# Transformer layer: mixing attention, cross attention, top-k routed mixture of experts

A Trainium2 kernel in raw Bass, and a series of changes to it. Each change is traced through the code, then its result is given.

The first large block walks over the batches as a pipeline: jobs named in `TIMETABLE` share two PSUM work banks, and each step works on the next, the current and the previous batch. The tensor engine does the products, the scalar and vector engines empty the banks, GpSimd helps with elementwise work, and the sync stream issues most DMAs. For each batch the router leaves a weight matrix in `weight`, which `keep_weight` stores four times in the DRAM tensor `router`. A second block runs 32 experts, two per loop trip, on the merged tokens and stores four partial outputs per expert in `o_parts`. A final block works on four slots of `fin`, `pick_now` and `o_in`, multiplies, adds and stores to `out`; counting semaphores order the engines.

## The inputs

The reference program's inputs, by name, type and shape:

~~~text
x: float32 [16, 224, 512]
ctx_512: float32 [16, 750, 256]
L0_attn_Wq: float32 [512, 512]
L0_attn_Wk: float32 [512, 512]
L0_attn_Wo: float32 [512, 512]
L0_attn_U_b: float32 [512, 128]
L0_attn_V_b: float32 [512, 128]
L0_attn_W_b: float32 [512, 128]
L0_attn_bias_b: float32 [512]
L0_attn_U_t: float32 [512, 128]
L0_attn_V_t: float32 [512, 128]
L0_attn_W_t: float32 [512, 128]
L0_attn_X_t: float32 [512, 128]
L0_attn_bias_t: float32 [512]
L0_attn_alpha: float32 []
L0_xattn_Wq: float32 [512, 512]
L0_xattn_Wkv: float32 [1024, 256]
L0_xattn_Wo: float32 [512, 512]
L0_ffn_gate_w: float32 [32, 512]
L0_ffn_gate_b: float32 [32]
L0_ffn_w1: float32 [32, 513, 2048]
L0_ffn_w2: float32 [32, 2049, 512]
~~~

## The kernel

This version passes the check below. Parts that the changes do not touch are left out, as marked.

~~~python
from contextlib import ExitStack
import concourse.bass as bass
from concourse import mybir
F32 = mybir.dt.float32
F32R = mybir.dt.float32r
ALU = mybir.AluOpType
ACT = mybir.ActivationFunctionType
AX = mybir.AxisListType
P = 128
BANK = 512
TOPK = 8
EPS = 1e-5
NEG = -3.0e38
TIMETABLE = (
    [(0, s, j) for s, j in ((1, "v4"), (2, "v5"), (3, "q3"), (4, "k3.0"), (5, "k3.1"),
                            (6, "xt0"), (7, "xt1"), (9, "pa"), (11, "out0"), (13, "out1"),
                            (14, "pc"), (15, "pz"))]
    + [(1, s, j) for s, j in ((2, "mix0"), (3, "mix1"), (4, "ct0"), (5, "ct1"), (6, "ct2"),
                              (7, "ct3"), (8, "yt0"), (9, "yt1"), (11, "q0"), (12, "k0.0"),
                              (13, "k0.1"))]
    + [(2, s, j) for s, j in ((0, "rt0"), (1, "rt1"), (3, "gate"), (8, "q1"), (10, "k1.0"),
                              (11, "k1.1"), (13, "wt0"), (14, "wt1"))]
# ... lines 23 to 25 left out
NEXT = {"xt0", "xt1", "pa", "pc", "pz", "mix0", "mix1", "yt0", "yt1", "ct0", "ct1", "ct2", "ct3",
        "q0", "k0.0", "k0.1", "q1", "k1.0", "k1.1", "q2", "k2.0", "k2.1", "v0", "v1", "v2", "v3"}
PAST = {"out0", "out1", "rt0", "rt1", "gate", "wt0", "wt1", "merge", "mt"}
ORDER = [j for _, _, j in TIMETABLE]
STEPS = 16
UNIT_AT = 1
PV_AT = {6: 0, 10: 1}
LAST_PV_AT = 1
SUM_AT = {6: 0, 10: 1, 14: 2}
TURN_AT = 11
ROWS_AT = 13
LATE_AT = 2
MAXIMA = ((2, 2, 1, 0, 1, 2, 2, 2, 2, 1, 1), (1, 2, 0, 0, 2, 2, 2, 2, 2, 2, 1),
          (2, 2, 1, 0, 1, 1, 2, 2, 2, 1, 2), (1, 2, 2, 0, 1, 2, 1, 2, 2, 2, 1))
def maxima_at(kt, s):
    done = sum(MAXIMA[kt][:s])
    return range(done, done + sum(MAXIMA[kt][s:s + 1]))
def build(nc, x, ctx_in, aWq, aWk, aWo, U_b, V_b, W_b, bias_b, U_t, V_t, W_t, X_t, bias_t, alpha,
          xWq, xWkv, xWo, gate_w, gate_b, w1, w2, out):
    B, T, D = x.shape
    _, S, DC = ctx_in.shape
    R = V_b.shape[1]
    E, _, H = w1.shape
    NH = 16
    HD = D // NH
    SCALE = float(HD) ** -0.5
    KD, KC = D // P, DC // P
    TT = T // 2
    SK = 125
    NK = S // SK
    SC = (0, 376, S)
    G = KD
    LAST = B - 1
    assert T == 224 and NK * SK == S and R == P and G == 4 and 4 * HD == P and E == 32
    PRO = ["xt0", "xt1", "pa", "pc", "pz", "ct0", "ct1", "ct2", "ct3", "mix0", "mix1", "v0", "v1",
           "yt0", "yt1", "q0", "k0.0", "k0.1", "q1", "k1.0", "k1.1", "q2", "k2.0", "k2.1", "v2", "v3"]
    assert set(PRO) == NEXT and PRO[-2:] == ORDER[-2:]
    SEQ = {"pro": PRO, "first": [j for j in ORDER if j not in PAST], "mid": ORDER,
           "last": [j for j in ORDER if j not in NEXT], "tail": [j for j in ORDER if j in PAST]}
    N_PRO, N_FIRST, N_MID = len(PRO), len(SEQ["first"]), len(ORDER)
    BASE = {"pro": 0, "first": N_PRO, "mid": N_PRO + N_FIRST - N_MID,
# ... lines 67 to 69 left out
    def place(job, kind):
        return BASE[kind] + SEQ[kind].index(job)
    def number(job, kind, b):
        n = place(job, kind)
        return b * N_MID + n if kind == "mid" else n
    def batch_of(job, kind, b):
        return b + 1 if job in NEXT else b - 1 if job in PAST else b
    def before(job, kind, b):
        n = SEQ[kind].index(job)
        if n >= 2:
            p = SEQ[kind][n - 2]
            return p, batch_of(p, kind, b)
        if kind == "pro":
            return None
        if kind == "tail":
            p = SEQ["last"][n - 2]
            return p, batch_of(p, "last", b - 1)
        return PRO[n - 2], b
    es = ExitStack()
    with es:
        def sem(name):
            return es.enter_context(nc.semaphore(name))
        def sb(stack, name, shape, dt=F32):
            return stack.enter_context(nc.sbuf_tensor(name, shape, dt))
        bank = [es.enter_context(nc.psum_tensor(f"bank{i}", [P, BANK], F32)) for i in range(8)]
        router = nc.dram_tensor("router", [B, 4, E, T], F32).ap()
        o_parts = nc.dram_tensor("o_parts", [B, 4, E, D], F32).ap()
        ident = sb(es, "ident", [P, P])
        merged_T = sb(es, "merged_T", [P, KD, E, B])
        b1_rows = sb(es, "b1_rows", [P, 4, P])
        b1_loaded = sem("b1_loaded")
        SLOTS = 8
        D1, H1 = KD * P, H
        HC = H // BANK
        HT = BANK // P
        chunk_in = [sem(f"chunk_in{i}") for i in range(SLOTS)]
        ones = sb(es, "ones", [P, T])
        halves = sb(es, "halves", [P, 2])
        eps_tile = sb(es, "eps_tile", [P, 2])
        relay = sb(es, "relay", [1, 8])
        bias_row = sb(es, "bias_row", [TT, D])
        wo_T = sb(es, "wo_T", [P, KD, D])
        gate_T = sb(es, "gate_T", [P, KD, E])
        gate_bias = sb(es, "gate_bias", [E, 1])
        home = ExitStack()
        filled = [0]
# ... lines 116 to 151 left out
        with ExitStack() as st:
# ... lines 153 to 176 left out
            loads = [("xq", n_xq[:], rows(xWq)), ("ao", n_ao[:], rows(aWo)),
# ... lines 178 to 185 left out
                     ("bt", bcol[:, 1, :], bias_t.rearrange("(k p) -> p k", p=P)),
                     ("al", al[:], alpha.to_broadcast((P, 1)))]
            loaded = {name: sem(f"loaded_{name}") for name, _, _ in loads}
            flips = []
# ... lines 190 to 199 left out
            NF = len(flips)
            N_SETUP = NF + 1 + 2 * KD + 2 + 1
            with nc.Block() as block:
                @block.sync
                def _(sp):
                    for name, dst, src in loads:
                        with nc.allow_non_contiguous_dma("bias columns"):
                            sp.dma_start(dst, src).then_inc(loaded[name], 16)
                    sp.dma_start(x_in[:], x[0, :, :].rearrange("(t p) d -> p t d", p=TT)
                                 ).then_inc(x_loaded, 16)
                    sp.dma_start(ctx_nat[:], ctx_in[0, :, :].rearrange("(k p) d -> p k d", p=SK)
                                 ).then_inc(ctx_loaded, 16)
                    for name in ("gb", "xt"):
                        sp.wait_ge(loaded[name], 16)
                @block.gpsimd
                def _(pool):
                    nc.gpsimd.memset(ident[:], 0.0).then_inc(s_iz, 1)
                    pool.wait_ge(s_iz, 1)
                    nc.gpsimd.affine_select(out=ident[:], in_=ident[:], compare_op=ALU.not_equal,
                                            fill=1.0, base=0, pattern=[[-1, P]],
                                            channel_multiplier=1).then_inc(s_id, 1)
                    nc.gpsimd.memset(halves[:], -0.5)
                    nc.gpsimd.memset(eps_tile[:], EPS)
                    nc.gpsimd.memset(relay[:], 0.0)
# ... lines 224 to 272 left out
                def _(act):
                    n = 0
                    for group in flips:
                        act.wait_ge(s_full, n + 1)
                        nc.scalar.copy(group[0][1], bank[n % 8][:]).then_inc(s_out, 1)
                        n += 1
                    act.wait_ge(s_full, n + 1)
                    nc.scalar.copy(gate_T[:].rearrange("p k e -> p (k e)"),
                                   bank[n % 8][:, 0:KD * E]).then_inc(s_out, 1)
                    n += 1
                    for dst in (in_q, in_k):
                        for m in range(KD):
                            act.wait_ge(s_full, n + 1)
                            nc.scalar.copy(dst[:, m, :], bank[n % 8][:, 0:2 * R]).then_inc(s_out, 1)
                            n += 1
                    act.wait_ge(s_full, n + 1)
                    nc.scalar.copy(mix_out[:, 0, :], bank[n % 8][:]).then_inc(s_out, 1)
                    n += 1
                    act.wait_ge(s_full, n + 1)
                    act.wait_ge(loaded["al"], 16)
                    nc.scalar.mul(mix_out[:, 1, :], bank[n % 8][:], al[:, 0:1]).then_inc(s_out, 1)
                    n += 1
                    act.wait_ge(s_full, n + 1)
                    nc.scalar.copy(bias_row[:], bank[n % 8][0:TT, :]).then_inc(s_out, 1)
                @block.vector
                def _(dve):
                    nc.vector.memset(ones[:], 1.0).then_inc(s_one, 1)
                    dve.wait_ge(s_one, 1)
                    nc.vector.tensor_tensor_scan(inv_count[:], ones[:], ones[:], 0.0, ALU.mult,
                                                 ALU.add).then_inc(s_cnt, 1)
                    dve.wait_ge(s_cnt, 1)
                    nc.vector.reciprocal(inv_count[:], inv_count[:]).then_inc(s_cnt, 1)
                    for name in ("bb", "bt", "al"):
                        dve.wait_ge(loaded[name], 16)
                    nc.vector.tensor_scalar(bmix[:], bcol[:, 1, :], al[:, 0:1], None,
                                            ALU.mult).then_inc(s_bias, 1)
                    dve.wait_ge(s_bias, 1)
                    nc.vector.tensor_tensor(bmix[:], bmix[:], bcol[:, 0, :],
                                            ALU.add).then_inc(s_bias, 1)
                    dve.wait_ge(s_bias, 2)
                    nc.vector.tensor_copy(bwide[:], bmix[:].unsqueeze(2).to_broadcast([P, KD, TT])
                                          ).then_inc(s_bias, 1)
        def load_chunk(sp, e, q, slot):
            if q < 2:
                src = w1[bass.ds(e, 1), q * 2 * P:(q + 1) * 2 * P, :].rearrange(
                    "o (k p) n -> p (o k) n", p=P)
                dst = ring[:, slot, :].rearrange("p (k n) -> p k n", k=2)
                sp.dma_start(dst, src).then_inc(chunk_in[slot], 16)
                return
            t0 = (q - 2) * 2
            src = w2[bass.ds(e, 1), 0:H1, :].rearrange(
                "o (c t p) n -> p (o c) t n", t=HT, p=P)[:, :, t0:t0 + 2, :]
            dst = ring[:, slot, :].rearrange("p (c t n) -> p c t n", c=HC, t=2)
            for c in range(HC):
                sp.dma_start(dst[:, c], src[:, c]).then_inc(chunk_in[slot], 16)
# ... lines 328 to 363 left out
        inv_sum = sb(lay, "inv_sum", [E, 1])
        weight = sb(lay, "weight", [P, T])
        expo = weight[0:E, :]
        weight_T = sb(lay, "weight_T", [TT, 2, E])
        merged = sb(lay, "merged", [P, D])
# ... lines 369 to 415 left out
        weight_ready = sem("weight_ready")
        router_stored = sem("router_stored")
        constants = sem("constants")
        OUT = {"xt0": (xt_ready, 2, 0), "xt1": (xt_ready, 2, 1), "pa": (scanned, 3, 0),
# ... lines 420 to 431 left out
        def wait_out(eng, job, b):
            s, per, i = OUT[job]
            eng.wait_ge(s, b * per + (i + 1))
        def group_before(b, kt):
            return (kt - 1, b + 1) if kt else (G - 1, b)
        def isint(b):
            return isinstance(b, int)
        def jobs_at(kind, kt, s):
            return [j for g, st_, j in TIMETABLE if (g, st_) == (kt, s) and j in SEQ[kind]]
        def bank_of(job, kind):
            return bank[place(job, kind) % 2]
# ... lines 443 to 450 left out
        def chunk(c):
            return slice(SC[c], SC[c + 1])
        def batches(eng, step):
            step("pro", -1)
            step("first", 0)
            with eng.Fori(1, LAST) as b:
                step("mid", b)
            step("last", LAST)
            step("tail", LAST + 1)
        with nc.Block() as block:
            @block.sync
            def _(sp):
                def value(x):
                    return x if isint(x) else sp.snap(x)
                def load_x(b):
                    b = value(b)
                    sp.wait_ge(x1_ready, b * 2)
                    sp.dma_start(x_in[:], x[b, :, :].rearrange("(t p) d -> p t d", p=TT)
                                 if isint(b) else x[bass.ds(b, 1), :, :].rearrange(
                                     "o (t p) d -> p (o t) d", p=TT)).then_inc(x_loaded, 16)
                def load_ctx(b):
                    b = value(b)
                    sp.wait_ge(ctx_ready, b * 4)
                    sp.dma_start(ctx_nat[:], ctx_in[b, :, :].rearrange("(k p) d -> p k d", p=SK)
                                 if isint(b) else ctx_in[bass.ds(b, 1), :, :].rearrange(
                                     "o (k p) d -> p (o k) d", p=SK)).then_inc(ctx_loaded, 16)
                def stack(b, kt):
                    slot = kt
                    q_count = value(b * 4 + (kt + 1))
                    k_count = value(b * 8 + 2 * (kt + 1))
                    sp.wait_ge(q_ready, q_count)
                    for j in range(4):
                        src = slice(j * HD, (j + 1) * HD)
                        for r, part in enumerate((q_hi, q_hi, q_lo)):
                            sp.dma_start(q_st[slot][r * HD:(r + 1) * HD, j, :].bitcast(F32),
                                         part[src, :].bitcast(F32)).then_inc(q_stacked[slot], 16)
                    sp.wait_ge(k_ready, k_count)
                    for j in range(4):
                        src = slice(j * HD, (j + 1) * HD)
                        for r, part in enumerate((k_hi, k_lo, k_hi)):
                            sp.dma_start(k_st[slot][r * HD:(r + 1) * HD, j, :].bitcast(F32),
                                         part[src, :].bitcast(F32)).then_inc(k_stacked[slot], 16)
                def store(b):
                    sp.wait_ge(x2_ready, b * 2 + 2)
                    dst = out[b, :, :].rearrange("(t p) d -> p t d", p=TT) if isint(b) else \
                        out[bass.ds(b, 1), :, :].rearrange("o (t p) d -> p (o t) d", p=TT)
                    sp.dma_start(dst, x2[:]).then_inc(x2_stored, 16)
                def keep_weight(b):
                    sp.wait_ge(weight_ready, b + 1)
                    for q in range(4):
                        sp.dma_start(router[bass.ds(b, 1), q, :, :].rearrange("o e t -> e (o t)"),
                                     weight[0:E, :]).then_inc(router_stored, 16)
                def first_weights(slots):
                    for slot in slots:
                        load_chunk(sp, slot // 4, slot % 4, slot)
                def expert_biases():
                    QB = HC * HT
                    per = P // QB
                    for e in range(E):
                        r = e % per * QB
                        sp.dma_start(b1_rows[r:r + QB, e // per, :],
                                     w1[e, D1, :].rearrange("(q n) -> q n", n=P)
                                     ).then_inc(b1_loaded, 16)
                def step(kind, b):
                    if kind == "pro":
                        stack(0, 0)
                        stack(0, 1)
                        stack(0, 2)
                        return
                    if kind == "tail":
                        sp.wait_ge(scores_ready, (LAST * 4 + 3) * 12 + 1)
                        first_weights([6])
# ... lines 523 to 536 left out
                        if kt == 0 and kind != "last":
                            load_ctx(b + 1)
                        if kt == 3 and kind != "first":
                            keep_weight(b - 1)
                        if kind == "last" and kt == 1:
                            expert_biases()
                            sp.wait_ge(x1_ready, 2 * B)
                            first_weights([0])
                            sp.wait_ge(v_ready, NK * B)
                            sp.wait_ge(q_ready, 4 * B)
                            sp.wait_ge(k_ready, 8 * B)
                            first_weights([1, 2])
                            sp.wait_ge(q_stacked[3], 192 * B)
                            sp.wait_ge(k_stacked[3], 192 * B)
                            first_weights([3])
                        if kind == "last" and kt >= 2:
                            sp.wait_ge(scores_ready, (LAST * 4 + kt - 1) * 12)
                            first_weights([2 + kt])
                batches(sp, step)
                sp.wait_ge(x2_stored, 16 * B)
                sp.wait_ge(router_stored, 64 * B)
            @block.gpsimd
            def _(pool):
                def fill_constants():
                    pool.drain()
                    nc.gpsimd.memset(weight[:], 0.0).then_inc(constants, 1)
                    nc.gpsimd.memset(merged[:], 0.0).then_inc(constants, 1)
                    pool.wait_ge(constants, 2)
                    for i in range(G):
                        nc.gpsimd.memset(k_st[i][3 * HD:3 * HD + 2, :, :].bitcast(F32), 1.0
                                         ).then_inc(constants, 1)
                    pool.wait_ge(constants, 6)
                def root(which, n):
                    pool.drain()
                    pool.wait_ge(agg_done, n * 2 + 2)
                    nc.gpsimd.tensor_tensor(rstd[:, which, :], mean_var[:, which, :, 1],
                                            eps_tile[0:TT, :], ALU.add).then_inc(eps_done, 1)
                    pool.wait_ge(eps_done, n + 1)
                    nc.gpsimd.tensor_tensor(rstd[:, which, :], rstd[:, which, :],
                                            halves[0:TT, :], ALU.pow).then_inc(rstd_done, 1)
                def bias(b):
                    pool.drain()
                    pool.wait_ge(xh_ready, b * 4 + 2)
                    nc.gpsimd.tensor_tensor(x_in[:], x_in[:],
                                            bias_row[:].unsqueeze(1).to_broadcast([TT, 2, D]),
                                            ALU.add).then_inc(x_bias_ready, 1)
                def keep(b):
                    pool.drain()
# ... lines 585 to 587 left out
                    nc.gpsimd.tensor_tensor(
                        x1_kept[:], x1[:], ones[0:TT, 0:1].unsqueeze(2).to_broadcast([TT, 2, D]),
                        ALU.mult).then_inc(x1_kept_ready, 1)
                def sum_keys(b, kt, c):
# ... lines 592 to 595 left out
                    if c == 0:
                        if not (isint(b) and b == 0 and kt == 0):
                            pool.wait_ge(den_done, b * 4 + kt)
                        nc.gpsimd.tensor_tensor(psum_keys[:], lo, hi, ALU.add
                                                ).then_inc(keys_summed, 1)
                        return
                    pool.wait_ge(keys_summed, (b * 4 + kt) * 3 + c)
                    nc.gpsimd.tensor_tensor(psum_keys[:], psum_keys[:], lo, ALU.add
                                            ).then_inc(pool_chain, 1)
                    pool.wait_ge(pool_chain, (b * 4 + kt) * 2 + c)
                    nc.gpsimd.tensor_tensor(psum_keys[:], psum_keys[:], hi, ALU.add
                                            ).then_inc(keys_summed, 1)
                def step(kind, b):
# ... lines 609 to 633 left out
            def _(act):
# ... lines 635 to 662 left out
                                       ).then_inc(k_hi_ready, 1)
                    elif job[0] == "v":
                        act.wait_ge(work_full, full)
                        nc.scalar.copy(v[:, i, :], ps[0:SK, :]).then_inc(s, 1)
                    elif job == "gate":
                        act.wait_ge(work_full, full)
                        nc.scalar.activation(logits[:], ps[0:E, 0:T], ACT.Identity,
                                             bias=gate_bias[:, 0:1]).then_inc(s, 1)
                    elif job[:2] == "wt":
                        act.wait_ge(work_full, full)
                        nc.scalar.copy(weight_T[:, i, :], ps[0:TT, 0:E]).then_inc(s, 1)
                    elif job == "merge":
                        if isint(bb) or kind == "mid":
                            act.wait_ge(constants, 4)
                        act.wait_ge(work_full, full)
                        nc.scalar.copy(merged[0:E, :], ps[0:E, :]).then_inc(s, 1)
                def router_exp(b):
                    if isint(b) and b == 0:
                        act.wait_ge(constants, 4)
                    else:
                        act.wait_ge(router_stored, b * 64)
                    act.wait_ge(neg_ready, b + 1)
                    nc.scalar.activation(expo[:], logits[:], ACT.Exp, bias=neg_top[:, 0:1],
                                         accum_out=expo_sum[:]).then_inc(expo_ready, 1)
                def exp(b, kt, u):
                    c, j = u // 4, u % 4
                    n = 3 * kt + c
                    if not (isint(b) and b == 0 and n < 2):
                        act.wait_ge(pv_done, b * 12 + (n - 1))
                        act.wait_ge(keys_summed, b * 12 + (n - 1))
                    act.wait_ge(scores_ready, (b * 4 + kt) * 12 + (u + 1))
                    nc.scalar.activation(probs[n % 2][:, j, :], bank[5 + u % 2][0:SK, 0:2 * T],
                                         ACT.Exp, scale=SCALE).then_inc(probs_ready, 1)
                def stack_max(b, kt):
                    slot = kt
                    act.wait_ge(max_ready, b * 4 + (kt + 1))
                    for r, part in enumerate((max_hi, max_lo)):
                        row = 3 * HD + r
                        act.dma_start(q_st[slot][row:row + 1, :, :].rearrange(
                            "o j (t n) -> o (j t) n", t=2).bitcast(F32), part[:, :].bitcast(F32)
                                     ).then_inc(max_stacked[slot], 16)
# ... lines 704 to 726 left out
            def _(dve):
# ... lines 728 to 765 left out
                def fill(job, kind, b):
# ... lines 767 to 770 left out
                    if job == "pa":
                        dve.wait_ge(work_full, full)
                        nc.vector.tensor_tensor(
                            a_mix[:], ps[:, 0:2 * T].rearrange("p (g n) -> p g n", g=2),
                            inv_count[:].unsqueeze(1).to_broadcast([P, 2, T]), ALU.mult
                        ).then_inc(s, 1)
                    elif job == "pc":
                        dve.wait_ge(work_full, full)
                        nc.vector.tensor_tensor_scan(c_mix[:, 0, :], ones[:], ps[:, 0:T], 0.0,
                                                     ALU.mult, ALU.add).then_inc(mixed, 1)
                        nc.vector.tensor_tensor_scan(c_mix[:, 1, :], ones[:], ps[:, T:2 * T], 0.0,
                                                     ALU.mult, ALU.add).then_inc(s, 1)
                    elif job == "pz":
                        dve.wait_ge(work_full, full)
                        nc.vector.tensor_tensor_scan(z_mix[:], ones[:], ps[:, 0:T], 0.0,
                                                     ALU.mult, ALU.add).then_inc(s, 1)
                        dve.wait_ge(scanned, bb * 3 + 2)
                        dve.wait_ge(mixed, bb * 4 + 1)
# ... lines 789 to 796 left out
                    elif job[:3] == "mix":
# ... lines 798 to 802 left out
                        nc.vector.tensor_tensor(x1[:, i, :], ps[0:TT, :], x_in[:, i, :],
                                                ALU.add).then_inc(s, 1)
                    elif job[0] == "q":
                        dve.wait_ge(work_full, full)
# ... lines 807 to 816 left out
                    elif job[:3] == "out":
# ... lines 818 to 822 left out
                        nc.vector.tensor_tensor(x2[:, i, :], ps[0:TT, :], x1_kept[:, i, :],
                                                ALU.add).then_inc(s, 1)
                    elif job == "mt":
                        dve.wait_ge(work_full, full)
                        nc.vector.tensor_copy(
                            merged_T[:, :, :, bass.ds(bb, 1)],
                            ps[:].rearrange("p (k e o) -> p k e o", k=KD, o=1)[:, :, 0:E, :]
                        ).then_inc(s, 1)
# ... lines 831 to 842 left out
                def router_weight(b):
                    dve.wait_ge(expo_ready, b + 1)
                    nc.vector.reciprocal(inv_sum[:], expo_sum[:]).then_inc(router_chain, 1)
                    dve.wait_ge(router_chain, b * 3 + 3)
                    nc.vector.scalar_tensor_tensor(out=weight[0:E, :], in0=expo[:], scalar=inv_sum[:, 0:1],
                                                   in1=chosen[:], op0=ALU.mult, op1=ALU.mult
                                                   ).then_inc(weight_ready, 1)
# ... lines 850 to 950 left out
            def _(pe):
                def fill(job, kind, b):
# ... lines 953 to 1023 left out
                    elif job[:2] == "wt":
                        pe.wait_ge(weight_ready, bb + 1)
                        last = nc.tensor.transpose(ps[0:TT, 0:P], weight[:, i * TT:(i + 1) * TT],
                                                   ident[:])
                    elif job == "merge":
# ... lines 1029 to 1039 left out
                def scores(b, kt, n):
# ... lines 1041 to 1049 left out
                    nc.tensor.matmul(bank[2 + n % 3][0:TT, 0:SC[c + 1] - SC[c]],
                                     q_st[slot][0:3 * HD, j, t * TT:(t + 1) * TT],
                                     k_st[slot][0:3 * HD, j, chunk(c)],
                                     start=True, stop=True).then_inc(s_full1, 1)
                def turn_max(b, kt):
                    pe.wait_ge(q_max_ready, b * 4 + (kt + 1))
                    nc.tensor.transpose(bank[2][0:8, 0:TT], q_max[:], ident[0:TT, 0:TT]
                                        ).then_inc(s_full1, 1)
                def scores_T(b, kt, u):
# ... lines 1059 to 1067 left out
                    for kk in range(2):
                        k = 2 * c + kk
                        last = nc.tensor.matmul(bank[5 + u % 2][0:SK, kk * T:(kk + 1) * T],
                                                k_st[slot][:, j, k * SK:(k + 1) * SK],
                                                q_st[slot][:, j, :], start=True, stop=True)
                    last.then_inc(scores_ready, 1)
                def values(b, kt, c):
# ... lines 1075 to 1090 left out
                def denominators(b, kt):
                    pe.wait_ge(keys_summed, (b * 4 + kt) * 3 + 3)
                    for j in range(4):
                        last = nc.tensor.matmul(bank[7][j * HD:(j + 1) * HD, T:2 * T],
                                                ones[0:SK, 0:HD], psum_keys[:, j, :],
                                                start=True, stop=True)
                    last.then_inc(den_done, 1)
                def last_values(kind, b, kt):
# ... lines 1099 to 1147 left out
        WAYS = 4
        fin = [sb(es, f"fin{i}", [TT, 2, D]) for i in range(WAYS)]
        o_in = [sb(es, f"o_in{i}", [P, D]) for i in range(WAYS)]
        pick_now = [sb(es, f"pick_now{i}", [P, T]) for i in range(WAYS)]
        b1_flipped = sem("b1_flipped")
        b1_ready = sem("b1_ready")
# ... lines 1154 to 1163 left out
        o_stored = [sem(f"o_stored{i}") for i in range(2)]
        fin_loaded = [sem(f"fin_loaded{i}") for i in range(WAYS)]
        scat_full = sem("scat_full")
        fin_ready = sem("fin_ready")
        fin_stored = [sem(f"fin_stored{i}") for i in range(WAYS)]
        NB1 = E * HC * HT // P
        def load_tokens(sp, b, slot):
            sp.dma_start(fin[slot][:], out[bass.ds(b, 1), :, :].rearrange(
                "o (t p) d -> p (o t) d", p=TT)).then_inc(fin_loaded[slot], 16)
            sp.dma_start(pick_now[slot][:], router[bass.ds(b, 1), :, :, :].rearrange(
                "o c e t -> (o c e) t")).then_inc(fin_loaded[slot], 16)
        with nc.Block() as block:
            @block.sync
            def _(sp):
                def weights(i, e2, first):
                    e = i * 2 + e2
                    for q in range(4) if not first else ():
                        slot = e2 * 4 + q
                        if q < 2:
                            sp.wait_ge(h_full, i * 2 + (e2 - 1))
                        else:
                            sp.wait_ge(o_full, i * 2 + (e2 - 1))
                        load_chunk(sp, e, q, slot)
                    if not first:
                        sp.wait_ge(o_out, i * 2 + (e2 - 1))
                    else:
                        sp.wait_ge(cleared, 2)
                    sp.dma_start(b2_wide[0:B, e2, :],
                                 w2[bass.ds(e, 1), H1, :].to_broadcast([B, D])
                                 ).then_inc(b2_loaded[e2], 16)
                weights(0, 0, True)
                weights(0, 1, True)
                with sp.Fori(1, E // 2) as i:
                    weights(i, 0, False)
                    weights(i, 1, False)
                for slot in range(WAYS):
                    load_tokens(sp, slot, slot)
            @block.gpsimd
            def _(pool):
                nc.gpsimd.memset(b2_wide[:], 0.0).then_inc(cleared, 1)
                nc.gpsimd.memset(tok[:], 0.0).then_inc(cleared, 1)
                def keep_parts(i, e2):
                    e = i * 2 + e2
                    pool.wait_ge(o_out, i * 2 + (e2 + 1))
                    for c in range(4):
                        pool.dma_start(o_parts[:, c, bass.ds(e, 1), :].rearrange(
                            "b o n -> b (o n)"), o_sb[c * 32:c * 32 + B, e2, :]
                        ).then_inc(o_stored[e2], 16)
                with pool.Fori(0, E // 2) as i:
                    keep_parts(i, 0)
                    keep_parts(i, 1)
                for e2 in range(2):
                    pool.wait_ge(o_stored[e2], 32 * E)
            @block.scalar
            def _(act):
                def hidden(i, e2, first):
                    e = i * 2 + e2
                    act.wait_ge(h_full, e + 1)
                    if not first:
                        act.wait_ge(ht_full, e - 1)
                    nc.scalar.copy(hid[:, e2, :], bank[e2][:]).then_inc(h_out, 1)
                    act.wait_ge(ht_biased, e + 1)
                    if not first:
                        act.wait_ge(o_full, e - 1)
                    nc.scalar.activation(hid_T[:, e2].rearrange("p t m -> p (t m)"),
                                         bank[2 + e2][:], ACT.Gelu).then_inc(ht_ready, 1)
                hidden(0, 0, True)
                hidden(0, 1, True)
                with act.Fori(1, E // 2) as i:
                    hidden(i, 0, False)
                    hidden(i, 1, False)
            @block.vector
            def _(dve):
                dve.wait_ge(b1_flipped, 1)
                nc.vector.tensor_copy(b1_T[:].rearrange("p e c t -> p (e c t)"), bank[4][:]
                                      ).then_inc(b1_ready, 1)
                dve.wait_ge(cleared, 2)
                def take(i, e2, first):
                    e = i * 2 + e2
                    if not first:
                        dve.wait_ge(h_full, e - 1)
                    nc.vector.tensor_copy(tok[:, e2, :, 0:B],
                                          merged_T[:, :, bass.ds(e, 1), :].rearrange(
                                              "p k o b -> p (k o) b")).then_inc(tok_ready, 1)
                def add_biases(i, e2, first):
                    e = i * 2 + e2
                    dve.wait_ge(ht_full, e + 1)
                    if first and e2 == 0:
                        dve.wait_ge(b1_ready, 1)
                    for t in range(HT):
                        ps = bank[2 + e2][:, t * P:(t + 1) * P].rearrange("p (c m) -> p c m", c=HC)
                        last = nc.vector.tensor_tensor(
                            ps, ps, b1_T[:, bass.ds(e, 1), :, t].rearrange(
                                "p o c -> p (o c)").unsqueeze(2).to_broadcast([P, HC, 32]),
                            ALU.add)
                    last.then_inc(ht_biased, 1)
                def part_out(i, e2, first):
                    e = i * 2 + e2
                    dve.wait_ge(o_full, e + 1)
                    dve.wait_ge(b2_loaded[e2], i * 16 + 16)
                    if not first:
                        dve.wait_ge(o_stored[e2], i * 64)
                    nc.vector.tensor_tensor(o_sb[:, e2, :], bank[5 + e2][:], b2_wide[:, e2, :],
                                            ALU.add).then_inc(o_out, 1)
                def pair(i, first):
                    for e2 in range(2):
                        take(i, e2, first)
                        add_biases(i, e2, first)
                        part_out(i, e2, first)
                pair(0, True)
                with dve.Fori(1, E // 2) as i:
                    pair(i, False)
            @block.tensor
            def _(pe):
                pe.wait_ge(b1_loaded, 16 * E)
                for g in range(NB1):
                    last = nc.tensor.transpose(bank[4][:, g * P:(g + 1) * P], b1_rows[:, g, :],
                                               ident[:])
                last.then_inc(b1_flipped, 1)
                def expert(i, e2, first):
                    e = i * 2 + e2
                    pe.wait_ge(tok_ready, e + 1)
                    if not first:
                        pe.wait_ge(h_out, e - 1)
                    for kd in range(KD):
                        slot = e2 * 4 + kd // 2
                        if kd % 2 == 0:
                            pe.wait_ge(chunk_in[slot], i * 16 + 16)
                        for c in range(HC):
                            col = (kd % 2) * H + c * BANK
                            last = nc.tensor.matmul(bank[e2][c * 32:(c + 1) * 32, :],
                                                    tok[:, e2, kd, :],
                                                    ring[:, slot, col:col + BANK],
                                                    start=(kd == 0), stop=(kd == KD - 1))
                    last.then_inc(h_full, 1)
                    pe.wait_ge(h_out, e + 1)
                    if not first:
                        pe.wait_ge(ht_ready, e - 1)
                    for t in range(HT):
                        last = nc.tensor.transpose(bank[2 + e2][:, t * P:(t + 1) * P],
                                                   hid[:, e2, t * P:(t + 1) * P], ident[:])
                    last.then_inc(ht_full, 1)
                    pe.wait_ge(ht_ready, e + 1)
                    if not first:
                        pe.wait_ge(o_out, e - 1)
                    for t in range(HT):
                        slot = e2 * 4 + 2 + t // 2
                        if t % 2 == 0:
                            pe.wait_ge(chunk_in[slot], (i * 16 + 16) * HC)
                        for c in range(HC):
                            col = (c * 2 + t % 2) * D
                            last = nc.tensor.matmul(bank[5 + e2][c * 32:(c + 1) * 32, :],
                                                    hid_T[:, e2, t, c * 32:(c + 1) * 32],
                                                    ring[:, slot, col:col + D],
                                                    start=(t == 0), stop=(t == HT - 1))
                    last.then_inc(o_full, 1)
                expert(0, 0, True)
                expert(0, 1, True)
                with pe.Fori(1, E // 2) as i:
                    expert(i, 0, False)
                    expert(i, 1, False)
        with nc.Block() as block:
            @block.sync
            def _(sp):
                def load(i, slot, first):
                    b = i * WAYS + slot
                    if not first:
                        sp.wait_ge(fin_stored[slot], i * 16)
                        load_tokens(sp, b, slot)
                    sp.dma_start(o_in[slot][:], o_parts[bass.ds(b, 1), :, :, :].rearrange(
                        "o c e n -> (o c e) n")).then_inc(fin_loaded[slot], 16)
                for slot in range(WAYS):
                    load(0, slot, True)
                with sp.Fori(1, B // WAYS) as i:
                    for slot in range(WAYS):
                        load(i, slot, False)
            @block.scalar
            def _(act):
                def turn(i, slot):
                    b = i * WAYS + slot
                    act.wait_ge(fin_ready, i * (2 * WAYS) + (slot * 2 + 2))
                    act.dma_start(out[bass.ds(b, 1), :, :].rearrange(
                        "o (t p) d -> p (o t) d", p=TT), fin[slot][:]
                    ).then_inc(fin_stored[slot], 16)
                with act.Fori(0, B // WAYS) as i:
                    for slot in range(WAYS):
                        turn(i, slot)
                for slot in range(WAYS):
                    act.wait_ge(fin_stored[slot], 16 * (B // WAYS))
            @block.vector
            def _(dve):
                def add(i, slot):
                    for t in range(2):
                        dve.wait_ge(scat_full, i * (2 * WAYS) + (slot * 2 + t + 1))
                        nc.vector.tensor_tensor(fin[slot][:, t, :], fin[slot][:, t, :],
                                                bank[slot * 2 + t][0:TT, :], ALU.add
                                                ).then_inc(fin_ready, 1)
                with dve.Fori(0, B // WAYS) as i:
                    for slot in range(WAYS):
                        add(i, slot)
            @block.tensor
            def _(pe):
                def scatter(i, slot, first):
                    pe.wait_ge(fin_loaded[slot], i * 48 + 48)
                    for t in range(2):
                        if not first:
                            pe.wait_ge(fin_ready, i * (2 * WAYS) + (slot * 2 + t + 1 - 2 * WAYS))
                        nc.tensor.matmul(bank[slot * 2 + t][0:TT, :],
                                         pick_now[slot][:, t * TT:(t + 1) * TT], o_in[slot][:],
                                         start=True, stop=True).then_inc(scat_full, 1)
                for slot in range(WAYS):
                    scatter(0, slot, True)
                with pe.Fori(1, B // WAYS) as i:
                    for slot in range(WAYS):
                        scatter(i, slot, False)
_INS = ["x", "ctx_512", "L0_attn_Wq", "L0_attn_Wk", "L0_attn_Wo", "L0_attn_U_b", "L0_attn_V_b",
        "L0_attn_W_b", "L0_attn_bias_b", "L0_attn_U_t", "L0_attn_V_t", "L0_attn_W_t",
        "L0_attn_X_t", "L0_attn_bias_t", "L0_attn_alpha", "L0_xattn_Wq", "L0_xattn_Wkv",
        "L0_xattn_Wo", "L0_ffn_gate_w", "L0_ffn_gate_b", "L0_ffn_w1", "L0_ffn_w2"]
def kernel(**inputs):
    import numpy as _np
    import concourse.bacc as _bacc
    from concourse.bass_utils import run_bass_kernel_spmd as _run
    nc = _bacc.Bacc("TRN2", target_bir_lowering=False, num_devices=1)
    arrays, args = {}, []
    for name in _INS:
        a = _np.ascontiguousarray(inputs[name])
        if a.ndim == 0:
            a = a.reshape(1)
        arrays[f"in_{name}"] = a
        args.append(nc.dram_tensor(f"in_{name}", a.shape, mybir.dt.from_np(a.dtype),
                                   kind="ExternalInput").ap())
    args.append(nc.dram_tensor("out_0", inputs["x"].shape, F32, kind="ExternalOutput").ap())
    build(nc, *args)
    r = _run(nc, [arrays], core_ids=[0])
    return r.results[0]["out_0"]
~~~

## The check

Each version is built for the chip and then run in the instruction-level simulator with its race detector on. The run must end, and the outputs must be finite and agree with the reference within bounds. A version can fail by a data race (a PSUM bank conflict among them), a semaphore race, a deadlock, NaN or inf, wrong values, a read of memory that it has not written, or a refusal by the build. The simulator fills memory that was never written with NaN and refuses most reads of bytes that still belong to an earlier tile.

## Change 1, to the kernel above

This one passes the check and is taken as given; some later changes start from it.

~~~diff
--- before.py
+++ after.py
@@ -554,7 +554,7 @@
                             first_weights([2 + kt])
                 batches(sp, step)
                 sp.wait_ge(x2_stored, 16 * B)
-                sp.wait_ge(router_stored, 64 * B)
+                sp.wait_ge(router_stored, 16 * B)
             @block.gpsimd
             def _(pool):
                 def fill_constants():
@@ -680,7 +680,7 @@
                     if isint(b) and b == 0:
                         act.wait_ge(constants, 4)
                     else:
-                        act.wait_ge(router_stored, b * 64)
+                        act.wait_ge(router_stored, b * 16)
                     act.wait_ge(neg_ready, b + 1)
                     nc.scalar.activation(expo[:], logits[:], ACT.Exp, bias=neg_top[:, 0:1],
                                          accum_out=expo_sum[:]).then_inc(expo_ready, 1)
~~~

## Change 2, on top of change 1

~~~diff
--- before.py
+++ after.py
@@ -497,9 +497,9 @@
                     sp.dma_start(dst, x2[:]).then_inc(x2_stored, 16)
                 def keep_weight(b):
                     sp.wait_ge(weight_ready, b + 1)
-                    for q in range(4):
-                        sp.dma_start(router[bass.ds(b, 1), q, :, :].rearrange("o e t -> e (o t)"),
-                                     weight[0:E, :]).then_inc(router_stored, 16)
+                    sp.dma_start(router[bass.ds(b, 1), :, :, :].rearrange("o c e t -> e (o c) t"),
+                                 weight[0:E, :].unsqueeze(1).to_broadcast([E, 4, T])
+                                 ).then_inc(router_stored, 16)
                 def first_weights(slots):
                     for slot in slots:
                         load_chunk(sp, slot // 4, slot % 4, slot)
@@ -680,7 +680,7 @@
                     if isint(b) and b == 0:
                         act.wait_ge(constants, 4)
                     else:
-                        act.wait_ge(router_stored, b * 16)
+                        act.wait_ge(router_stored, b * 64)
                     act.wait_ge(neg_ready, b + 1)
                     nc.scalar.activation(expo[:], logits[:], ACT.Exp, bias=neg_top[:, 0:1],
                                          accum_out=expo_sum[:]).then_inc(expo_ready, 1)
~~~

The change replaces the four stores in `keep_weight` by one DMA with a broadcast source and sets the wait in `router_exp` to `b * 64`. Two things are to be checked: whether the one DMA writes each element of the four copies in `router` from the right element of `weight`, and whether `router_stored` can reach each value that `router_exp` awaits.

The destination, `router[bass.ds(b, 1), :, :, :].rearrange("o c e t -> e (o c) t")`, has shape [32, 4, 224]. The source, `weight[0:E, :].unsqueeze(1).to_broadcast([E, 4, T])`, has the same shape and repeats each row over its middle index. Element (e, c, t) therefore carries `weight[e, t]` to `router[b, c, e, t]`. Only the source repeats, and each destination element is named once, so this place holds.

`keep_weight` is what raises `router_stored`, now by one increment of 16 per batch. It runs under `if kt == 3 and kind != "first":`, so the step of batch 1 issues `keep_weight(0)` and the count becomes 16. `router_exp(1)` waits for `b * 64`, which is 64, and the scalar engine parks 48 short.

The next 16 belong to `keep_weight(1)`, which waits for `weight_ready` at 2. `router_weight(1)` gives that second count, but first it waits for `expo_ready` at 2, which only the activation in `router_exp(1)` raises. Scalar waits for sync, sync for vector, and vector for scalar, be it at these waits or at earlier ones: the circle is closed and the run cannot end.

Verdict: it deadlocks.

Result: the version deadlocked.

~~~text
DeadlockException: Deadlock detected!
simulate(): machine quiescent with 10 timeline(s) still parked — deadlock:
  Core 0: SP waits for DVE, DVE waits for ACT, ACT waits for SP.
  The program has branches, so an instruction said to be still to come may never run.
  Core 0: SP is stuck at I-616 (DMACopy, kernel.py:485): q_ready (Sem145) is 13 and must be >= 14. DVE I-2641 (TensorTensor, kernel.py:808) adds 1 on each pass of its loop, and DVE is stuck in that loop at I-3021; 4 more instructions would add to it.
  Core 0: DVE is stuck at I-3021 (TensorTensor, kernel.py:808): q_hi_ready (Sem144) is 13 and must be >= 14. ACT I-1515 (TensorCopy, kernel.py:655) adds 1 on each pass of its loop, and ACT is stuck in that loop at I-1778; 4 more instructions would add to it.
[cut]
~~~

## Change 3, to the kernel above

~~~diff
--- before.py
+++ after.py
@@ -1364,18 +1364,18 @@
             @block.tensor
             def _(pe):
                 def scatter(i, slot, first):
-                    pe.wait_ge(fin_loaded[slot], i * 48 + 48)
+                    pe.wait_ge(fin_loaded[slot], i * 96 + 96)
                     for t in range(2):
                         if not first:
-                            pe.wait_ge(fin_ready, i * (2 * WAYS) + (slot * 2 + t + 1 - 2 * WAYS))
+                            pe.wait_ge(fin_ready, i * 4 + (slot * 2 + t - 3))
                         nc.tensor.matmul(bank[slot * 2 + t][0:TT, :],
                                          pick_now[slot][:, t * TT:(t + 1) * TT], o_in[slot][:],
                                          start=True, stop=True).then_inc(scat_full, 1)
-                for slot in range(WAYS):
-                    scatter(0, slot, True)
-                with pe.Fori(1, B // WAYS) as i:
-                    for slot in range(WAYS):
-                        scatter(i, slot, False)
+                scatter(0, 0, True)
+                scatter(0, 1, True)
+                with pe.Fori(1, B // 2) as i:
+                    scatter(i, 0, False)
+                    scatter(i, 1, False)
 _INS = ["x", "ctx_512", "L0_attn_Wq", "L0_attn_Wk", "L0_attn_Wo", "L0_attn_U_b", "L0_attn_V_b",
         "L0_attn_W_b", "L0_attn_bias_b", "L0_attn_U_t", "L0_attn_V_t", "L0_attn_W_t",
         "L0_attn_X_t", "L0_attn_bias_t", "L0_attn_alpha", "L0_xattn_Wq", "L0_xattn_Wkv",
~~~

The change rewrites the tensor engine's `scatter` loop in the final block to use two slots per iteration, with new thresholds on `fin_loaded` and `fin_ready`, leaving the other engines' loops as they are. Two things are to be checked: whether `fin_loaded[slot]` can reach `i * 96 + 96` at each wait, and whether `scat_full` and the banks follow the slot order that `add` expects.

Slot 0 gets its first loads from two places. `load_tokens` in the expert block issues two DMAs, for `fin` and `pick_now`, and `load(0, 0, True)` issues one more for `o_in`. Each adds 16, so `fin_loaded[0]` stands at 48. `scatter(0, 0, True)` now waits for `i * 96 + 96`, which is 96, and the tensor engine parks at its first wait. Further increments come from `load(1, 0, False)`, which begins with `sp.wait_ge(fin_stored[slot], i * 16)`. That 16 is given by `turn(0, 0)`, which waits for `fin_ready` at 2; `add(0, 0)` raises `fin_ready` but waits for `scat_full` at 1, and the parked tensor engine raises `scat_full`. Tensor, sync, scalar and vector wait in a ring at 48, 0, 0 and 0.

The slot order holds a second fault. `add` takes slots 0 to 3 and reads `bank[0]` to `bank[7]`, while the new loop fills only `bank[0]` to `bank[3]`, so `add(0, 2)` would take `bank[4]` without its product. The first wait is met before any matmul of the final block, so the run stops there, deadlocked.

Verdict: it deadlocks.

Result: the version deadlocked.

~~~text
DeadlockException: Deadlock detected!
simulate(): machine quiescent with 22 timeline(s) still parked — deadlock:
  Core 0: ACT waits for DVE, DVE waits for PE, PE waits for SP, SP waits for ACT.
  The program has branches, so an instruction said to be still to come may never run.
  Core 0: ACT is stuck at I-6612 (FusedRegOps, just before kernel.py:1345): fin_ready (Sem216) is 0 and must be >= 2. DVE I-6384 (TensorTensor, kernel.py:1358) would add 1, but DVE is stuck at it; 7 more instructions would add to it.
  Core 0: DVE is stuck at I-6384 (TensorTensor, kernel.py:1358): scat_full (Sem215) is 0 and must be >= 1. PE I-6418 (Matmult, kernel.py:1371) would add 1, but PE is stuck at it; 7 more instructions would add to it.
[cut]
~~~

## Change 4, on top of change 1

~~~diff
--- before.py
+++ after.py
@@ -497,9 +497,9 @@
                     sp.dma_start(dst, x2[:]).then_inc(x2_stored, 16)
                 def keep_weight(b):
                     sp.wait_ge(weight_ready, b + 1)
-                    for q in range(4):
-                        sp.dma_start(router[bass.ds(b, 1), q, :, :].rearrange("o e t -> e (o t)"),
-                                     weight[0:E, :]).then_inc(router_stored, 16)
+                    sp.dma_start(router[bass.ds(b, 1), :, :, :].rearrange("o c e t -> e (o c) t"),
+                                 weight[0:E, :].unsqueeze(1).to_broadcast([E, 4, T])
+                                 ).then_inc(router_stored, 16)
                 def first_weights(slots):
                     for slot in slots:
                         load_chunk(sp, slot // 4, slot % 4, slot)
~~~

The change replaces the four stores in `keep_weight` by one DMA that broadcasts `weight[0:E, :]` into all four copies in `router`. Two things are to be checked: whether the source and destination patterns pair each element of `weight` with its place in every copy, and whether `router_stored` at `b * 16` in `router_exp` means that all earlier stores have finished reading `weight`.

With E = 32 and T = 224, the destination view `"o c e t -> e (o c) t"` is [32, 4, 224] and the source `weight[0:E, :].unsqueeze(1).to_broadcast([E, 4, T])` has that shape too. Index (e, c, t) reads `weight[e, t]` and writes `router[b, c, e, t]`. Dim 0 alone selects the SBUF partition, and no destination element is named twice. `load_tokens` later reads `"o c e t -> (o c e) t"`, so row c * 32 + e receives expert e in each copy. The pairing holds.

Each call of `keep_weight` now adds 16 once, so batches 0 to b - 1 add exactly 16 * b, the value `router_exp` awaits: 16 at b = 1, 32 at b = 2. The store of batch b cannot stand in for a missing part, because `keep_weight(b)` waits for `weight_ready` at b + 1, which follows `router_exp(b)` through `expo_ready`. By the Trainium skill's page "DMA: Bandwidth & Descriptors" the full 16 means that all data has landed, so every read of `weight` by these stores is over; the tensor engine's transposes, which also read it, are ordered as before the change. The final `sp.wait_ge(router_stored, 16 * B)` likewise counts all B stores.

Verdict: it passes the check.

Result: the version passed the check.

## Change 5, on top of change 1

~~~diff
--- before.py
+++ after.py
@@ -92,7 +92,7 @@
         def sb(stack, name, shape, dt=F32):
             return stack.enter_context(nc.sbuf_tensor(name, shape, dt))
         bank = [es.enter_context(nc.psum_tensor(f"bank{i}", [P, BANK], F32)) for i in range(8)]
-        router = nc.dram_tensor("router", [B, 4, E, T], F32).ap()
+        router = nc.dram_tensor("router", [B, E, T], F32).ap()
         o_parts = nc.dram_tensor("o_parts", [B, 4, E, D], F32).ap()
         ident = sb(es, "ident", [P, P])
         merged_T = sb(es, "merged_T", [P, KD, E, B])
@@ -497,9 +497,8 @@
                     sp.dma_start(dst, x2[:]).then_inc(x2_stored, 16)
                 def keep_weight(b):
                     sp.wait_ge(weight_ready, b + 1)
-                    for q in range(4):
-                        sp.dma_start(router[bass.ds(b, 1), q, :, :].rearrange("o e t -> e (o t)"),
-                                     weight[0:E, :]).then_inc(router_stored, 16)
+                    sp.dma_start(router[bass.ds(b, 1), :, :].rearrange("o e t -> e (o t)"),
+                                 weight[0:E, :]).then_inc(router_stored, 16)
                 def first_weights(slots):
                     for slot in slots:
                         load_chunk(sp, slot // 4, slot % 4, slot)
@@ -1196,8 +1195,6 @@
                 with sp.Fori(1, E // 2) as i:
                     weights(i, 0, False)
                     weights(i, 1, False)
-                for slot in range(WAYS):
-                    load_tokens(sp, slot, slot)
             @block.gpsimd
             def _(pool):
                 nc.gpsimd.memset(b2_wide[:], 0.0).then_inc(cleared, 1)
@@ -1326,56 +1323,61 @@
             @block.sync
             def _(sp):
                 def load(i, slot, first):
-                    b = i * WAYS + slot
+                    b = i * 2 + slot
                     if not first:
                         sp.wait_ge(fin_stored[slot], i * 16)
-                        load_tokens(sp, b, slot)
+                    sp.dma_start(fin[slot][:], out[bass.ds(b, 1), :, :].rearrange(
+                        "o (t p) d -> p (o t) d", p=TT)).then_inc(fin_loaded[slot], 16)
+                    for q in range(4):
+                        sp.dma_start(pick_now[slot][q * E:(q + 1) * E, :],
+                                     router[bass.ds(b, 1), :, :].rearrange("o e t -> e (o t)")
+                                     ).then_inc(fin_loaded[slot], 16)
                     sp.dma_start(o_in[slot][:], o_parts[bass.ds(b, 1), :, :, :].rearrange(
                         "o c e n -> (o c e) n")).then_inc(fin_loaded[slot], 16)
-                for slot in range(WAYS):
-                    load(0, slot, True)
-                with sp.Fori(1, B // WAYS) as i:
-                    for slot in range(WAYS):
-                        load(i, slot, False)
+                load(0, 0, True)
+                load(0, 1, True)
+                with sp.Fori(1, B // 2) as i:
+                    load(i, 0, False)
+                    load(i, 1, False)
             @block.scalar
             def _(act):
                 def turn(i, slot):
-                    b = i * WAYS + slot
-                    act.wait_ge(fin_ready, i * (2 * WAYS) + (slot * 2 + 2))
+                    b = i * 2 + slot
+                    act.wait_ge(fin_ready, i * 4 + (slot * 2 + 2))
                     act.dma_start(out[bass.ds(b, 1), :, :].rearrange(
                         "o (t p) d -> p (o t) d", p=TT), fin[slot][:]
                     ).then_inc(fin_stored[slot], 16)
-                with act.Fori(0, B // WAYS) as i:
-                    for slot in range(WAYS):
-                        turn(i, slot)
-                for slot in range(WAYS):
-                    act.wait_ge(fin_stored[slot], 16 * (B // WAYS))
+                with act.Fori(0, B // 2) as i:
+                    turn(i, 0)
+                    turn(i, 1)
+                for slot in range(2):
+                    act.wait_ge(fin_stored[slot], 16 * (B // 2))
             @block.vector
             def _(dve):
                 def add(i, slot):
                     for t in range(2):
-                        dve.wait_ge(scat_full, i * (2 * WAYS) + (slot * 2 + t + 1))
+                        dve.wait_ge(scat_full, i * 4 + (slot * 2 + t + 1))
                         nc.vector.tensor_tensor(fin[slot][:, t, :], fin[slot][:, t, :],
                                                 bank[slot * 2 + t][0:TT, :], ALU.add
                                                 ).then_inc(fin_ready, 1)
-                with dve.Fori(0, B // WAYS) as i:
-                    for slot in range(WAYS):
-                        add(i, slot)
+                with dve.Fori(0, B // 2) as i:
+                    add(i, 0)
+                    add(i, 1)
             @block.tensor
             def _(pe):
                 def scatter(i, slot, first):
-                    pe.wait_ge(fin_loaded[slot], i * 48 + 48)
+                    pe.wait_ge(fin_loaded[slot], i * 96 + 96)
                     for t in range(2):
                         if not first:
-                            pe.wait_ge(fin_ready, i * (2 * WAYS) + (slot * 2 + t + 1 - 2 * WAYS))
+                            pe.wait_ge(fin_ready, i * 4 + (slot * 2 + t - 3))
                         nc.tensor.matmul(bank[slot * 2 + t][0:TT, :],
                                          pick_now[slot][:, t * TT:(t + 1) * TT], o_in[slot][:],
                                          start=True, stop=True).then_inc(scat_full, 1)
-                for slot in range(WAYS):
-                    scatter(0, slot, True)
-                with pe.Fori(1, B // WAYS) as i:
-                    for slot in range(WAYS):
-                        scatter(i, slot, False)
+                scatter(0, 0, True)
+                scatter(0, 1, True)
+                with pe.Fori(1, B // 2) as i:
+                    scatter(i, 0, False)
+                    scatter(i, 1, False)
 _INS = ["x", "ctx_512", "L0_attn_Wq", "L0_attn_Wk", "L0_attn_Wo", "L0_attn_U_b", "L0_attn_V_b",
         "L0_attn_W_b", "L0_attn_bias_b", "L0_attn_U_t", "L0_attn_V_t", "L0_attn_W_t",
         "L0_attn_X_t", "L0_attn_bias_t", "L0_attn_alpha", "L0_xattn_Wq", "L0_xattn_Wkv",
~~~

The change keeps one copy of each batch in `router`, loads it four times into `pick_now`, drops the early `load_tokens` calls and runs the final block on two slots. Two things are to be checked: whether `fin_loaded[slot]` reaches `i * 96 + 96` exactly when all of a batch's loads have landed, and whether the `router_stored` thresholds match one store per batch.

Each `load` issues six DMAs on `fin_loaded[slot]`: one for `fin`, four for `pick_now`, one for `o_in`. That is 96 per trip, and `scatter` waits for `i * 96 + 96`, the sum of everything issued so far. The next trip cannot add early, since `load` first waits for `fin_stored[slot]` at `i * 16`. That store follows `fin_ready` at (i - 1) * 4 + slot * 2 + 2, hence both adds and both matmuls that read the slot. Rows q * 32 + e of `pick_now` match `"o c e n -> (o c e) n"` of `o_in`. The tensor engine's `i * 4 + (slot * 2 + t - 3)` is the previous add from that bank, and `add` and `turn` count by the same 4 per trip.

`keep_weight` now stores once, adding 16 per batch. `router_exp` waits for `b * 16`, all stores of batches 0 to b - 1; the store of batch b needs `weight_ready` at b + 1, which comes after. The sync stream's `16 * B` covers all B stores before its own loads of `router`. `load_tokens` keeps its four-index view but is no longer called.

Verdict: it passes the check.

Result: the version passed the check.

## Change 6, on top of change 4

~~~diff
--- before.py
+++ after.py
@@ -1196,8 +1196,6 @@
                 with sp.Fori(1, E // 2) as i:
                     weights(i, 0, False)
                     weights(i, 1, False)
-                for slot in range(WAYS):
-                    load_tokens(sp, slot, slot)
             @block.gpsimd
             def _(pool):
                 nc.gpsimd.memset(b2_wide[:], 0.0).then_inc(cleared, 1)
~~~

The change removes the loop that calls `load_tokens` for the first `WAYS` batches at the end of the expert block's sync stream. Two things are to be checked: whether `fin_loaded[slot]` reaches the 48 that `scatter(0, slot, True)` awaits, and whether `fin[slot]` and `pick_now[slot]` hold the first batches' data before the final block reads them.

`load(0, slot, True)` skips the branch `if not first:` that holds `load_tokens`, so on the first pass it issues one DMA, for `o_in`. The removed loop was what added 32 to each `fin_loaded[slot]` through `fin` and `pick_now`. The semaphore now stands at 16, while `scatter(0, 0, True)` waits for `i * 48 + 48`, which is 48. The tensor engine parks.

After the four first loads the sync stream enters its loop, where `load(1, 0, False)` waits for `fin_stored[0]` at 16. `turn(0, 0)` on the scalar engine issues that store after `fin_ready` reaches 2. `add(0, 0)` on the vector engine raises `fin_ready`, but waits for `scat_full` at 1, which only the parked matmul raises. Tensor waits for sync, sync for scalar, scalar for vector, vector for tensor.

The second place is broken too. No DMA brings batches 0 to 3 into `fin[slot]` or `pick_now[slot]`, so a first matmul would read a `pick_now[slot]` that nothing has loaded. The wait stands in front of that matmul, so the deadlock is met first.

Verdict: it deadlocks.

Result: the version deadlocked.

~~~text
DeadlockException: Deadlock detected!
simulate(): machine quiescent with 38 timeline(s) still parked — deadlock:
  Core 0: ACT waits for DVE, DVE waits for PE, PE waits for SP, SP waits for ACT.
  The program has branches, so an instruction said to be still to come may never run.
  Core 0: ACT is stuck at I-6604 (FusedRegOps, just before kernel.py:134
~~~
